# A change to a kernel

A Trainium2 kernel in raw Bass. Each change is traced through the code before it is run; then its result is given, and at the end why.

## The inputs

From the reference program:

~~~python
kernel_name = 'mk_conv_seq_d2_conv_nhwc256_r4_d8293d'
~~~

The reference program's inputs, by name, type and shape:

~~~text
x: float32 [16, 28, 28, 64]
L0_conv_ln1_g0: float32 [64]
L0_conv_ln1_b0: float32 [64]
L0_conv_qkv_w0: float32 [64, 192]
L0_conv_qkv_b0: float32 [192]
L0_conv_bias_tab0: float32 [169, 8]
L0_conv_proj_w0: float32 [64, 64]
L0_conv_proj_b0: float32 [64]
L0_conv_ln2_g0: float32 [64]
L0_conv_ln2_b0: float32 [64]
L0_conv_fc1_w0: float32 [64, 256]
L0_conv_fc1_b0: float32 [256]
L0_conv_fc2_w0: float32 [256, 64]
L0_conv_fc2_b0: float32 [64]
L0_conv_ln1_g1: float32 [64]
L0_conv_ln1_b1: float32 [64]
L0_conv_qkv_w1: float32 [64, 192]
L0_conv_qkv_b1: float32 [192]
L0_conv_bias_tab1: float32 [169, 8]
L0_conv_proj_w1: float32 [64, 64]
L0_conv_proj_b1: float32 [64]
L0_conv_ln2_g1: float32 [64]
L0_conv_ln2_b1: float32 [64]
L0_conv_fc1_w1: float32 [64, 256]
L0_conv_fc1_b1: float32 [256]
L0_conv_fc2_w1: float32 [256, 64]
L0_conv_fc2_b1: float32 [64]
L1_conv_gamma: float32 [1, 1, 1, 64]
L1_conv_beta: float32 [1, 1, 1, 64]
~~~

## The kernel

This version passes the check below. Parts that the changes do not touch are left out, as marked.

~~~python
import concourse.bass as bass
from concourse import mybir
from contextlib import ExitStack
F32 = mybir.dt.float32
F32R = mybir.dt.float32r
I32 = mybir.dt.int32
ACT = mybir.ActivationFunctionType
ALU = mybir.AluOpType
AX = mybir.AxisListType
IMAGES, SIDE, CH, HEADS, WS, SHIFT = 16, 28, 64, 8, 7, 3
HD = CH // HEADS
NTOK = WS * WS
WROW = SIDE // WS
PAIRS = IMAGES // 2
HALVES = 2 * PAIRS
WIN = 2 * WROW
TOK = WIN * NTOK
IMG_TOK = SIDE * SIDE
KROWS = 64 + NTOK
NROWS = 2 * NTOK
TILE = 4 * SIDE
TILES = IMG_TOK // TILE
PAIR_COLS = TILES * 128
LN_EPS = 1.001e-05
WH_EPS = 1e-05
WH_ITER = 5
GROUP = 16
THIRD = 3.0 / 8.0
MAGIC = float(0x5F3759DF)
NLINK = 8
TILES4 = 4
GWIN = WIN // 2
BANK = GWIN * 2 * NTOK
VECTORS = ['ln1_g', 'ln1_b', 'ln2_g', 'ln2_b', 'qkv_b', 'proj_b', 'fc2_b', 'fc1_b']
CON_AT, CON_COLS = {}, 0
# ... lines 36 to 40 left out
NRAW = 12 * CH
NVEC = 13
WGROUPS = ((0, 4), (4, 3))
XGROUPS = ((0, 1), (1, 4), (4, PAIRS))
def build(nc, x, par, gamma, beta, con, out):
    ctx = ExitStack()
    with ctx:
        def sb(name, shape, dt=F32):
            return ctx.enter_context(nc.sbuf_tensor(name, shape, dt))
        def sem(name):
            return ctx.enter_context(nc.semaphore(name))
        XW = [sb("XW0", [128, HALVES * TOK]), sb("XW1", [128, HALVES * TOK])]
# ... lines 53 to 56 left out
        XR = XW[0]
        conb = sb("conb", [128, CON_COLS])
        def con_view(name, rows=128):
            lo, n = CON_AT[name]
            return conb[0:rows, lo:lo + n]
# ... lines 62 to 83 left out
        G1, B1, G2, B2, QB, KB, VB, PB, F2B, FB = 0, 1, 2, 3, 4, 5, 6, 7, 8, 9
        vecb = sb("vecb", [128, 2, NVEC])
        P = []
# ... lines 87 to 103 left out
        kexp = sb("kexp", [128, 4, TOK])
        qexp = [sb(f"qexp{i}", [128, 4, TOK]) for i in range(2)]
        qsb = sb("qsb", [128, TOK])
        ksb = [sb(f"ksb{i}", [128, TOK]) for i in range(2)]
        vbd = [sb(f"vbd{i}", [KROWS, WIN * HEADS, 32]) for i in range(2)]
        nmax = sb("nmax", [KROWS, WIN, HEADS])
        nmaxw = sb("nmaxw", [KROWS, WIN, 2, HEADS], F32R)
# ... lines 111 to 114 left out
        dens = [nc.dram_tensor(f"dens{i}", (64, NTOK), F32, kind="Internal").ap() for i in range(2)]
# ... lines 116 to 138 left out
        psum = ctx.enter_context(nc.psum_tensor("psum", [128, 8, 512], F32))
        PS = [psum[:, i] for i in range(8)]
        SC = psum[:, 0:TILES4]
        bO, bA, bB, bX = PS[4], PS[5], PS[6], PS[7]
# ... lines 143 to 153 left out
        z_done, mz_done = sem("z_done"), sem("mz_done")
        w_link = sem("w_link")
        xc_ready, sq_done, var_ready, var_used, ln_link = (
            sem("xc_ready"), sem("sq_done"), sem("var_ready"), sem("var_used"), sem("ln_link"))
        xh_done, xl_done = sem("xh_done"), sem("xl_done")
        q_ready, k_ready, v_ready, s_ready, mxt_ready, st_ready, av_ready, proj_ready = (
            sem("q_ready"), sem("k_ready"), sem("v_ready"), sem("s_ready"), sem("mxt_ready"), sem("st_ready"),
            sem("av_ready"), sem("proj_ready"))
        q_done, k_done, v_done, exp_done, osb_done = (
            sem("q_done"), sem("k_done"), sem("v_done"), sem("exp_done"), sem("osb_done"))
        kexp_in, qexp_in = sem("kexp_in"), [sem(f"qexp_in{i}") for i in range(2)]
        max_done, nmaxw_done, rx_done, rec_done, res_done = (
            sem("max_done"), sem("nmaxw_done"), sem("rx_done"), sem("rec_done"), sem("res_done"))
# ... lines 167 to 173 left out
        relay_done = sem("relay_done")
        tt_ready, tt_done, cov_ready = sem("tt_ready"), sem("tt_done"), sem("cov_ready")
        w_pe, w_dve, w_pool = sem("w_pe"), sem("w_dve"), sem("w_pool")
        o_ready, o_done, s_out = sem("o_ready"), sem("o_done"), sem("s_out")
        def bias_of(p, table, blk, odd, grp, h4):
            t = p[table]
            rows = slice(0, KROWS)
            if table == "bn":
                rows, h4 = slice(64 * (h4 % 2), 64 * (h4 % 2) + NTOK), h4 // 2
            if blk:
                return t[rows, 1 if odd and grp else 0, h4, :, :]
            return t[rows, 0, h4, :, :].to_broadcast([rows.stop - rows.start, GWIN, 2 * NTOK])
        def xcols(blk, g):
            return XW[blk][:, bass.ds(g * TOK, TOK)]
        AHEAD = 3
        NSPLIT = HALVES - AHEAD
        NPREP = 6
        NCON, NPAR = 2, 3
        WSTEP = {n: i + 1 for i, n in enumerate(
# ... lines 193 to 195 left out
        PSTEP = {n: i + 1 for i, n in enumerate(
# ... lines 197 to 200 left out
        def _(sp):
            lo, n = CON_AT["ident"]
            sp.dma_start(conb[:, lo:lo + n], con["all"][:, lo:lo + n]).then_inc(s_ident, 16)
            for i, (b0, b1) in enumerate(XGROUPS):
                for b in range(b0, b1):
# ... lines 206 to 214 left out
            def spread_k(g1):
                sp.wait_ge(k_done, g1 + 1)
                if g1:
                    sp.wait_ge(s_ready, 2 * g1)
                for j in range(4):
                    sp.dma_start(kexp[j::4, j], ksb[g1 % 2][j::4, :]).then_inc(kexp_in, 16)
            def spread_q(g1):
                sp.wait_ge(q_done, g1 + 1)
                if g1 > 1:
                    sp.wait_ge(st_ready, 2 * (g1 - 1))
                for j in range(4):
                    sp.dma_start(qexp[g1 % 2][j::4, j], qsb[j::4, :]).then_inc(qexp_in[g1 % 2], 16)
            def gather(g, part):
                sp.wait_ge(osb_done, 2 * g + part + 1)
                if g:
                    sp.wait_ge(rec_done, 2 * g + part - 1)
                sp.dma_start(dpk[part][:, :], osb[part][HD::16, :].rearrange("q (j n) -> q j n", n=NTOK))\
                    .then_inc(den_in[part], 16)
            def to_rows(g, part):
                sp.wait_ge(rec_done, 2 * g + part + 1)
                if g:
                    sp.wait_ge(rec_in[part], 16 * g)
                sp.dma_start(dens[part], rpk[part][:, :]).then_inc(dens_in[part], 16)
            def from_rows(g, part):
                sp.wait_ge(dens_in[part], 16 * (g + 1))
                if g:
                    sp.wait_ge(att_done, 2 * g - 1 + part)
                sp.dma_start(rec[part][:, :], bass.AP(dens[part].tensor, 0, [[8 * NTOK, 8], [0, 16], [1, 8 * NTOK]]))\
                    .then_inc(rec_in[part], 16)
            sp.wait_ge(s_zero_x, 3)
            for blk in range(2):
                base = HALVES * blk
                for g1 in range(base, base + 2):
                    spread_k(g1)
                    spread_q(g1)
                for G in range(base, base + HALVES):
                    if G > base:
                        to_rows(G - 1, 0)
                        gather(G - 1, 1)
                        from_rows(G - 1, 0)
                        to_rows(G - 1, 1)
                        from_rows(G - 1, 1)
                    gather(G, 0)
                    if G + 2 < base + HALVES:
                        spread_k(G + 2)
                        spread_q(G + 2)
                G = base + HALVES - 1
                to_rows(G, 0)
                gather(G, 1)
                from_rows(G, 0)
                to_rows(G, 1)
                from_rows(G, 1)
            for b in range(PAIRS):
                sp.wait_ge(o_done, 2 * (b + 1))
                for w in range(2):
                    dst = out[b + PAIRS * w].rearrange("r q c -> (r q c)").rearrange("(p k) -> p k", p=TILE)
                    sp.dma_start(dst, pair_tok[b].rearrange("p (w k) -> p w k", w=2)[:, w, :]).then_inc(s_out, 16)
            sp.wait_ge(s_out, 16 * 2 * PAIRS)
        def pool_relay(pool, blk, b):
            src = XW[blk][:, bass.ds(b * 2 * TOK, 2 * TOK)].rearrange("p (i j r c) -> p i j r c", i=WROW, j=WROW, r=WS)
            if blk == 0:
# ... lines 276 to 306 left out
        def _(pool):
# ... lines 308 to 318 left out
            nc.gpsimd.memset(epsc[:, :], LN_EPS).then_inc(s_zero, 1)
            nc.gpsimd.memset(kexp[:, :, :], 0.0).then_inc(s_zero_x, 1)
            for i in range(2):
                nc.gpsimd.memset(qexp[i][:, :, :], 0.0).then_inc(s_zero_x, 1)
            pool.wait_ge(s_zero, 2)
            pool.wait_ge(s_zero_x, 3)
            for i in range(2):
                for w in range(2):
                    last = nc.gpsimd.memset(vbd[i][64 * w:64 * w + NTOK, :, 16 * w + HD:16 * w + HD + 1], 1.0)
            last.then_inc(s_zero, 1)
            def x_low(blk, g):
                pool.wait_ge(xh_done, NSPLIT * blk + g + 1)
                pool.wait_ge(xc_ready, HALVES * blk + g + AHEAD)
                nc.gpsimd.tensor_tensor(xl[:, :], xcols(blk, g + AHEAD), xh[:, :].bitcast(F32), ALU.subtract)\
                    .then_inc(xl_done, 1)
            def attn(g, part):
                pool.wait_ge(rec_in[part], 16 * (g + 1))
                pool.wait_ge(proj_ready, g)
                nc.gpsimd.tensor_tensor(
                    att[:, 4 * part:4 * part + 4, :], osb[part][:, :].rearrange("p (a n) -> p a n", a=4),
                    rec[part][:, :].rearrange("p (a n) -> p a n", a=4), ALU.mult).then_inc(att_done, 1)
            def step(base, g, first, split):
                if split:
                    x_low(base // HALVES, g)
                if not first:
                    attn(base + g - 1, 0)
                    attn(base + g - 1, 1)
            pool.wait_ge(s_con, 16 * NCON)
            for blk in range(2):
                base = HALVES * blk
                step(base, 0, True, True)
                step(base, 1, False, True)
                for it in range(1, PAIRS - 2):
                    for u in range(2):
                        step(base, it * 2 + u, False, True)
                for g in range(HALVES - 4, HALVES):
                    step(base, g, False, g + AHEAD < HALVES)
                attn(base + HALVES - 1, 0)
                attn(base + HALVES - 1, 1)
                if blk:
                    pool.wait_ge(w_dve, WSTEP["shift"])
                for it in range(0, PAIRS):
                    if blk == 0:
                        pool.wait_ge(mres_done, (it + 1) * 2)
                    pool_relay(pool, blk, it)
            pool.wait_ge(w_dve, WSTEP["trace"])
            nc.gpsimd.tensor_tensor(wcol[:, RSQ:RSQ + 1], wcol[:, TRACE:TRACE + 1], wcol[:, EXPO:EXPO + 1], ALU.pow)\
                .then_inc(w_pool, 1)
        @block.scalar
        def _(act):
# ... lines 369 to 371 left out
            act.dma_start(conb[:, mid:CON_COLS], con["all"][:, mid:CON_COLS]).then_inc(s_con, 16)
            act.dma_start(vecb[:, :, :].rearrange("p k v -> p (k v)"), par["vec"]).then_inc(s_par, 16)
            for k in range(2):
                act.dma_start(wraw[k], par["w"][k]).then_inc(s_par, 16)
# ... lines 376 to 379 left out
            def window_order(i):
                for b in range(*XGROUPS[i]):
                    dst = XW[0][:, b * IMG_TOK:(b + 1) * IMG_TOK]\
                        .rearrange("p (i j r c) -> p i r j c", i=WROW, j=WROW, r=WS)
                    for part, (t0, tn) in enumerate(WGROUPS):
                        n = 2 * b + part
                        act.wait_ge(s_tp, n + 1)
                        for t in range(tn):
                            src = PS[1 + n % 4][:, TILE * t:TILE * (t + 1)].rearrange("p (i r j) -> p i r j", i=WROW, r=WS)
                            last = nc.scalar.activation(dst[:, :, :, :, t0 + t], src, ACT.Copy)
                        last.then_inc(s_tpcp, 1)
            def square(g):
                act.wait_ge(xc_ready, g + 1)
                act.wait_ge(var_ready, g)
                nc.scalar.activation(sq[:, :], bX[:, 0:TOK], ACT.Square).then_inc(sq_done, 1)
            def variance(g, buf, first=False):
                act.wait_ge(var_ready, g + 1)
                if not first:
                    act.wait_ge(z_done, g - 1)
                nc.scalar.activation(lv[buf][:, :], bB[:, 0:TOK], ACT.Identity, bias=epsc[:, 0:1]).then_inc(var_used, 1)
            def x_high(blk, g):
                act.wait_ge(xc_ready, HALVES * blk + g + AHEAD)
                act.wait_ge(xl_done, NSPLIT * blk + g)
                nc.scalar.activation(xh[:, :], xcols(blk, g + AHEAD), ACT.Copy).then_inc(xh_done, 1)
            def evac_k(p, g1, buf, early=False):
                act.wait_ge(k_ready, g1 + 1)
                if not early:
                    act.wait_ge(st_ready, 2 * (g1 - 1))
                nc.scalar.activation(ksb[buf][:, :], bA[:, 0:TOK], ACT.Identity, bias=p["vec"][:, KB:KB + 1])\
                    .then_inc(k_done, 1)
            def evac_q(p, g1, buf, spread=None):
                act.wait_ge(q_ready, g1 + 1)
                act.wait_ge(s_ready, 2 * g1)
                if spread is not None:
                    act.wait_ge(qexp_in[1 - buf], 64 * spread)
                nc.scalar.activation(qsb[:, :], bB[:, 0:TOK], ACT.Identity, bias=p["vec"][:, QB:QB + 1])\
                    .then_inc(q_done, 1)
            def evac_v(g1, buf, prologue=False):
                act.wait_ge(v_ready, g1 + 1)
                if not prologue:
                    act.wait_ge(av_ready, 2 * (g1 - 1))
                for w in range(2):
                    nc.scalar.activation(vbd[buf][64 * w:64 * w + NTOK, :, 16 * w:16 * w + HD],
                                         bA[64 * w:64 * w + NTOK, :].rearrange("p (a d) -> p a d", d=HD),
                                         ACT.Copy).then_inc(v_done, 1)
            def expo(g, grp, first=False):
                act.wait_ge(st_ready, 2 * g + grp + 1)
                if not first:
                    act.wait_ge(av_ready, 2 * (g - 1) + grp + 1)
                for b in (0, 2):
                    nc.scalar.activation(pt[grp][:, b:b + 2, :], SC[0:KROWS, b:b + 2, 0:BANK], ACT.Exp)\
                        .then_inc(exp_done, 1)
            def o_copy(g, part, first=False):
                act.wait_ge(av_ready, 2 * g + part + 1)
                if not first:
                    act.wait_ge(att_done, 2 * (g - 1) + part + 1)
                nc.scalar.activation(osb[part][:, :], bO[:, 0:4 * NROWS], ACT.Copy).then_inc(osb_done, 1)
            def step(p, base, g, u, first, ahead, tail=None, pair=0):
                G = base + g
                f = first and base == 0
                expo(G, 0, f)
                if ahead > 1:
                    variance(G + 2, u)
                if not first:
                    o_copy(G - 1, 1, base == 0 and g == 1)
                if tail:
                    tail[0]()
                if ahead > 2:
                    x_high(base // HALVES, g)
                if ahead > 0:
                    evac_v(G + 1, 1 - u, f)
                expo(G, 1, f)
                if tail:
                    tail[1]()
                o_copy(G, 0, f)
                if ahead > 1:
                    evac_k(p, G + 2, u)
                    evac_q(p, G + 2, u, base // 2 + pair + 1)
                if ahead > 2:
                    square(G + 3)
            def start(p, base):
                evac_k(p, base, 0, True)
                evac_q(p, base, 0, base // 2 if base else None)
                evac_v(base, 0, True)
                if base:
                    square(base + 1)
                    act.wait_ge(mz_done, base)
                    variance(base + 1, 1)
                evac_k(p, base + 1, 1, True)
                evac_q(p, base + 1, 1, base // 2 + 1)
                square(base + 2)
            window_order(0)
# ... lines 472 to 477 left out
            window_order(2)
            act.wait_ge(s_tpcp, 2 * PAIRS)
            act.wait_ge(s_prep, NPREP)
            start(P[0], 0)
            for blk in range(2):
                base = HALVES * blk
                p = P[blk]
                if blk:
                    act.wait_ge(relay_done, 2)
                step(p, base, 0, 0, True, 3)
                if blk:
                    act.wait_ge(relay_done, PAIRS)
                step(p, base, 1, 1, False, 3)
                for it in range(1, PAIRS - 2):
                    for u in range(2):
                        step(p, base, it * 2 + u, u, False, 3, pair=it)
                def mstats(g, buf, first=False):
                    def msquare():
                        act.wait_ge(mxc, g + 1)
                        if not (blk == 0 and first and buf == 0):
                            act.wait_ge(mvar, g)
                        nc.scalar.activation(sq[:, :], mX[buf][:, 0:TOK], ACT.Square).then_inc(msq, 1)
                    def mvariance():
                        act.wait_ge(mvar, g + 1)
                        if first:
                            act.wait_ge(z_done, base + HALVES)
                        else:
                            act.wait_ge(mz_done, g - 1)
                        nc.scalar.activation(lv[buf][:, :], mV[:, 0:TOK], ACT.Identity, bias=epsc[:, 0:1])\
                            .then_inc(mvar_used, 1)
                    return msquare, mvariance
                def gelus(g, m, first=False):
                    for c in (2 * m, 2 * m + 1):
                        act.wait_ge(fc1_ready, 4 * g + c + 1)
                        if not first:
                            act.wait_ge(fc2_ready, g)
                        nc.scalar.activation(hid[c], mF1[c % 2][:, 0:TOK], ACT.Gelu,
                                             bias=p["vec"][:, FB + c:FB + c + 1]).then_inc(gelu_done, 1)
                def mstep(g, u, stats=None, first=False):
                    gelus(g, 0, first)
                    if stats:
                        stats[0]()
                    gelus(g, 1, first)
                    if stats:
                        stats[1]()
                def first_stats(u):
                    msquare, mvariance = mstats(base + u, u, True)
                    msquare()
                    mvariance()
# ... lines 527 to 538 left out
                    def next_variance():
                        act.wait_ge(mz_done, nxt - 1)
                        variance(nxt, 0, True)
# ... lines 542 to 558 left out
        def _(dve):
# ... lines 560 to 567 left out
            def chain(semaphore):
                count = [0]
                def link(ins):
                    count[0] += 1
                    ins.then_inc(semaphore, 1)
                    dve.wait_ge(semaphore, count[0])
                return link
            plink = chain(s_prep)
            def widen(k):
                for w in range(2):
                    r = slice(CH * w, CH * w + CH)
                    for lo, name in ((0, "wq"), (CH, "wk")):
                        last = nc.vector.tensor_copy(
                            P[k][name][r, :].rearrange("p (a w g) -> p a w g", w=2, g=2)[:, :, w, :],
                            wraw[k][r, lo:lo + CH].rearrange("p (a g) -> p a g", g=2))
                last.then_inc(s_wide, 1)
# ... lines 584 to 612 left out
            def table_copies(k):
                dve.wait_ge(s_turn, k + 1)
                for i in range(2):
                    r = slice(64 * i, 64 if i == 0 else KROWS)
                    nc.vector.tensor_copy(tabn[k][r, :].rearrange("p (j g m) -> p g j m", j=2, g=2),
                                          PS[0][r, 0:HEADS * NTOK].rearrange("p (m g j i) -> p i g j m", g=2, j=2, i=2)
                                          [:, i, :, :, ::-1])
                tlink(nc.vector.tensor_copy(tabt[k][:, :].rearrange("p (a g m) -> p g a m", a=TILES4, g=2),
                                            PS[5][0:KROWS, 0:HEADS * NTOK].rearrange("p (m g a) -> p g a m", g=2, a=TILES4)))
# ... lines 622 to 626 left out
                def windows(a, rows, banks=TILES4):
                    return a.rearrange("p (a b m) -> p a b m", a=banks, b=1).to_broadcast([rows, banks, n, 2 * NTOK])
                def heads(a, h=HEADS):
                    return a.rearrange("p (h m) -> p h m", h=h)
# ... lines 631 to 645 left out
                def ln(ins):
                    n[0] += 1
                    ins.then_inc(link, 1)
                    if n[0] in after:
                        after[n[0]]()
                    dve.wait_ge(link, NLINK * g + n[0])
# ... lines 652 to 662 left out
            def anorm(g, buf, after={}, first=False):
                norm(g, buf, bX, var_used, ln_link, z_done,
                     lambda: None if first else dve.wait_ge(v_ready, g - 1), after)
            def rowmax(g1, grp):
                dve.wait_ge(s_ready, 2 * g1 + grp + 1)
                for b in (0, 2):
                    nc.vector.tensor_reduce(
                        nmax[:, GWIN * grp:GWIN * grp + GWIN, :].rearrange("p w (g a) -> p a w g", g=2)[:, b:b + 2],
                        SC[0:KROWS, b:b + 2, 0:BANK].rearrange("p a (w g m) -> p a w g m", w=GWIN, g=2),
                        AX.X, ALU.max, negate=True).then_inc(max_done, 1)
            def split_max(g1):
                dve.wait_ge(max_done, 4 * (g1 + 1))
                dve.wait_ge(mxt_ready, g1)
                for w in range(2):
                    nc.vector.tensor_scalar(nmaxw[:, :, w, :], nmax[:, :, :], wmask[:, w:w + 1], None, ALU.mult)\
                        .then_inc(nmaxw_done, 1)
            def spread_max(g1):
                dve.wait_ge(mxt_ready, g1 + 1)
                dve.wait_ge(st_ready, 2 * g1)
                nc.vector.tensor_tensor(
                    rx[:, :, :], bB[:, 0:NTOK].rearrange("p (a n) -> p a n", a=1).to_broadcast([128, HEADS, NTOK]),
                    slot[:, :].rearrange("p (s a) -> p s a", a=1).to_broadcast([128, HEADS, NTOK]),
                    ALU.mult).then_inc(rx_done, 1)
            def recip(g, part, first=False):
                dve.wait_ge(den_in[part], 16 * (g + 1))
                if not first:
                    dve.wait_ge(dens_in[part], 16 * g)
                nc.vector.reciprocal(rpk[part][:, :], dpk[part][:, :]).then_inc(rec_done, 1)
            def residual(p, blk, base, g):
                dve.wait_ge(proj_ready, base + g + 1)
                nc.vector.scalar_tensor_tensor(xcols(blk, g), bA[:, 0:TOK], p["vec"][:, PB:PB + 1], xcols(blk, g),
                                               ALU.add, ALU.add).then_inc(res_done, 1)
            def step(p, blk, base, g, u, ahead):
                G = base + g
                first = g == 0
                if not first:
                    recip(G - 1, 0, blk == 0 and g == 1)
                def after_third():
                    if ahead > 0:
                        rowmax(G + 1, 0)
                    if not first:
                        recip(G - 1, 1, blk == 0 and g == 1)
                def after_sixth():
                    if ahead > 0:
                        rowmax(G + 1, 1)
                        split_max(G + 1)
                    if g > 1:
                        residual(p, blk, base, g - 2)
                if ahead > 1:
                    anorm(G + 2, u, {3: after_third, 6: after_sixth})
                else:
                    after_third()
                    after_sixth()
                if ahead > 0:
                    spread_max(G + 1)
            def start(base):
                if base:
                    dve.wait_ge(fc1_ready, 4 * base)
                    anorm(base + 1, 1, {3: lambda: rowmax(base, 0), 6: lambda: rowmax(base, 1)})
                else:
                    for grp in range(2):
                        rowmax(base, grp)
                split_max(base)
                spread_max(base)
# ... lines 727 to 743 left out
                def mnorm(g, buf, after={}, first=False):
                    norm(g, buf, mX[buf], mvar_used, mlink, mz_done,
                         lambda: dve.wait_ge(v_ready, base + HALVES) if first else dve.wait_ge(fc1_ready, 4 * (g - 1)),
                         after)
                def mresidual(g):
                    dve.wait_ge(fc2_ready, base + g + 1)
                    nc.vector.scalar_tensor_tensor(xcols(blk, g), mF2[:, 0:TOK], p["vec"][:, F2B:F2B + 1],
                                                   xcols(blk, g), ALU.add, ALU.add).then_inc(mres_done, 1)
# ... lines 752 to 796 left out
            def wdone(ins, name):
                ins.then_inc(w_dve, 1)
                done.append(name)
                assert WSTEP[name] == len(done)
                dve.wait_ge(w_dve, WSTEP[name])
            done = ["sum0", "shift"]
            N = float(IMAGES * IMG_TOK)
# ... lines 804 to 836 left out
            wdone(nc.vector.scalar_tensor_tensor(
                wfin[:, :].rearrange("p (w c) -> p w c", w=2), psig[:, 0, :].rearrange("p (w c) -> p w c", w=2),
                wcol[:, RSQ:RSQ + 1], gam[:, :].rearrange("p (a c) -> p a c", a=1).to_broadcast([128, 2, CH]),
                ALU.mult, ALU.mult), "wfin")
            dve.wait_ge(w_pe, PSTEP["bias"])
            wdone(nc.vector.tensor_copy(biasb[:, :], PS[6][0:TILE, 0:128]), "biasb")
            for b in range(PAIRS):
# ... lines 844 to 852 left out
        def _(pe):
            def mm(o, a, b, start=True, stop=True, **k):
                return nc.tensor.matmul(o, a, b, start=start, stop=stop, **k)
            def f_xc(blk, g):
                mm(bX[:, 0:TOK], centre[:, :], xcols(blk, g - HALVES * blk)).then_inc(xc_ready, 1)
            def f_xc_split(blk, g):
                pe.wait_ge(xl_done, NSPLIT * blk + g + 1)
                mm(bX[:, 0:TOK], centre_r[:, :], xh[:, :], True, False)
                mm(bX[:, 0:TOK], centre_r[:, :], xl[:, :], False, True).then_inc(xc_ready, 1)
            def f_var(g):
                pe.wait_ge(sq_done, g + 1)
                mm(bB[:, 0:TOK], avg64[:, :], sq[:, :]).then_inc(var_ready, 1)
            def f_qk(p, g1, buf):
                pe.wait_ge(z_done, g1 + 1)
                mm(bA[:, 0:TOK], p["wk"][:, :], z[buf][:, :]).then_inc(k_ready, 1)
                pe.wait_ge(rx_done, g1)
                mm(bB[:, 0:TOK], p["wq"][:, :], z[buf][:, :]).then_inc(q_ready, 1)
            def f_v(p, buf):
                for w in range(WIN):
                    for im in range(2):
                        r = slice(64 * im, 64 * im + 64)
                        last = mm(bA[64 * im:64 * im + NTOK, w * CH:(w + 1) * CH],
                                  z[buf][r, w * NTOK:(w + 1) * NTOK], p["wv2"][r, :])
                last.then_inc(v_ready, 1)
            def head_scores(still, moving, grp):
                for win in range(GWIN):
                    cols = slice((GWIN * grp + win) * NTOK, (GWIN * grp + win + 1) * NTOK)
                    for h4 in range(TILES4):
                        r = slice(32 * h4, 32 * h4 + 32)
                        for w in range(2):
                            last = mm(SC[64 * w:64 * w + NTOK, h4, 2 * NTOK * win:2 * NTOK * (win + 1)],
                                      still[r, cols], moving[r, 2 * w:2 * w + 2, cols], False, win == GWIN - 1)
                return last
            def scores(p, blk, odd, g1, grp, free=None):
                for h4 in range(TILES4):
                    if free and h4 % 2 == 0:
                        pe.wait_ge(*free(h4 // 2))
                    mm(SC[0:KROWS, h4, 0:BANK], dup_r[64 * (h4 % 2):64 * (h4 % 2) + NTOK, 0:KROWS], bias_of(p, "bn", blk, odd, grp, h4),
                       True, False)
                if grp == 0:
                    pe.wait_ge(kexp_in, 64 * (g1 + 1))
                    pe.wait_ge(q_done, g1 + 1)
                head_scores(qsb, kexp, grp).then_inc(s_ready, 1)
            def maxt(g1):
                pe.wait_ge(nmaxw_done, 2 * (g1 + 1))
                mm(bB[:, 0:50], nmaxw[:, :, :, :].rearrange("p a w h -> p (a w h)"), fold_r[:, :])\
                    .then_inc(mxt_ready, 1)
            def scores_t(p, blk, odd, g, grp, buf, pair, free=None):
                if grp == 0:
                    pe.wait_ge(rx_done, g + 1)
                for h4 in range(TILES4):
                    if free and h4 % 2 == 0:
                        pe.wait_ge(*free(h4 // 2))
                    mm(SC[0:KROWS, h4, 0:BANK], dup_r[0:KROWS, 0:KROWS], bias_of(p, "bt", blk, odd, grp, h4), True, False)
                    mm(SC[0:KROWS, h4, 0:BANK], sel_r[:, TILES4 * grp + h4, 0:KROWS],
                       rx[:, :, :].rearrange("p s n -> p (s n)"), False, False)
                if grp == 0:
                    pe.wait_ge(qexp_in[buf], 64 * (PAIRS * blk + pair + 1))
                head_scores(ksb[buf], qexp[buf], grp).then_inc(st_ready, 1)
            def pv(g, grp, buf, first=False):
                pe.wait_ge(exp_done, 4 * g + 2 * grp + 2)
                if grp == 0:
                    pe.wait_ge(v_done, 2 * g + 2)
                if not first:
                    pe.wait_ge(osb_done, 2 * g + grp)
                for win in range(GWIN):
                    for hg in range(2):
                        for h4 in range(TILES4):
                            c0 = (2 * win + hg) * NTOK
                            last = mm(bO[32 * h4:32 * h4 + 32, c0:c0 + NTOK],
                                      vbd[buf][:, (GWIN * grp + win) * HEADS + 4 * hg + h4, :],
                                      pt[grp][:, h4, c0:c0 + NTOK])
                last.then_inc(av_ready, 1)
            def proj(p, g):
                pe.wait_ge(att_done, 2 * g + 2)
                for hh in range(2):
                    last = mm(bA[:, 0:TOK], p["wph"][:, hh, :], att[:, :, hh * NTOK:(hh + 1) * NTOK], hh == 0, hh == 1)
                last.then_inc(proj_ready, 1)
            def step(p, blk, g, u, ahead, tail=None, pair=0):
                G = HALVES * blk + g
                first = g == 0
                nb = 1 - u
                scores_t(p, blk, u, G, 0, u, pair, None if first else lambda i: (exp_done, 4 * G - 1 + i))
                if ahead > 1:
                    pe.wait_ge(q_done, G + 2)
                    f_var(G + 2)
                if not first:
                    pv(G - 1, 1, nb)
                if ahead > 0:
                    scores(p, blk, nb, G + 1, 0, lambda i: (exp_done, 4 * G + 1 + i))
                    f_v(p, nb)
                    scores(p, blk, nb, G + 1, 1, lambda i: (max_done, 4 * G + 5 + i))
                if tail:
                    tail[0]()
                if g > 1:
                    pe.wait_ge(v_done, 2 * G + 4 if ahead > 0 else 2 * G + 2)
                    proj(p, G - 2)
                scores_t(p, blk, u, G, 1, u, pair,
                         (lambda i: (max_done, 4 * G + 7 + i)) if ahead > 0 else lambda i: (exp_done, 4 * G + 1 + i))
                if tail:
                    tail[1]()
                pv(G, 0, u, first and blk == 0)
                if ahead > 0:
                    if ahead > 1:
                        pe.wait_ge(var_used, G + 3)
                    maxt(G + 1)
                if ahead > 1:
                    if g > 1:
                        pe.wait_ge(res_done, G - 1)
                    else:
                        pe.wait_ge(v_done, 2 * G + 4)
                    f_qk(p, G + 2, u)
                if ahead > 2:
                    f_xc_split(blk, g)
            def start(blk):
                base, p = HALVES * blk, P[blk]
                pe.wait_ge(k_done, base + 1)
                f_v(p, 0)
                if blk:
                    f_xc(blk, base + 1)
                    pe.wait_ge(q_done, base + 1)
                    f_var(base + 1)
                pe.wait_ge(s_btab, blk + 1)
                if blk:
                    pe.wait_ge(mres_done, base)
                scores(p, blk, 0, base, 0)
                scores(p, blk, 0, base, 1, lambda i: (max_done, 4 * base + 1 + i))
                if blk:
                    pe.wait_ge(var_used, base + 2)
                pe.wait_ge(q_done, base + 1)
                maxt(base)
                pe.wait_ge(v_done, 2 * base + 2)
                f_qk(p, base + 1, 1)
                if blk:
                    pe.wait_ge(relay_done, 2)
                f_xc(blk, base + 2)
            def to_channels(i):
                pe.wait_ge(s_xin[i], 16 * 2 * (XGROUPS[i][1] - XGROUPS[i][0]))
                for b in range(*XGROUPS[i]):
                    src = pair_tok[b].rearrange("p (t k) -> p t k", k=128)
                    for part, (t0, tn) in enumerate(WGROUPS):
                        n = 2 * b + part
                        if n >= 4:
                            pe.wait_ge(s_tpcp, n - 3)
                        for t in range(tn):
                            last = nc.tensor.transpose(PS[1 + n % 4][:, TILE * t:TILE * (t + 1)], src[:, t0 + t, :],
                                                       ident[0:TILE, 0:TILE])
                        last.then_inc(s_tp, 1)
# ... lines 1001 to 1050 left out
            for blk in range(2):
                base = HALVES * blk
                p = P[blk]
                def m_xc(g, buf, first=False):
                    if not first:
                        pe.wait_ge(mz_done, base + g - 1)
                    mm(mX[buf][:, 0:TOK], centre[:, :], xcols(blk, g)).then_inc(mxc, 1)
                def m_var(g, first=False):
                    pe.wait_ge(msq, base + g + 1)
                    if not first:
                        pe.wait_ge(mvar_used, base + g)
                    mm(mV[:, 0:TOK], avg64[:, :], sq[:, :]).then_inc(mvar, 1)
                def fc1(g, c, buf, first):
                    if c == 0:
                        pe.wait_ge(mz_done, base + g + 1)
                    if not (first and c < 2):
                        pe.wait_ge(gelu_done, 4 * (base + g) + c - 1)
                    mm(mF1[c % 2][:, 0:TOK], p["f1"][:, c, :], z[buf][:, :]).then_inc(fc1_ready, 1)
                def fc2(g, c, first):
                    if c == 0 and not first:
                        pe.wait_ge(mres_done, base + g)
                    pe.wait_ge(gelu_done, 4 * (base + g) + c + 1)
                    last = mm(mF2[:, 0:TOK], p["f2"][:, c, :], hid[c], c == 0, c == 3)
                    if c == 3:
                        last.then_inc(fc2_ready, 1)
# ... lines 1076 to 1092 left out
                def mstats(g, u):
                    return [lambda: m_xc(g, u), lambda: m_var(g)]
                step(p, blk, 0, 0, 3)
                if blk:
                    pe.wait_ge(relay_done, PAIRS)
                step(p, blk, 1, 1, 3)
                for it in range(1, PAIRS - 2):
                    for u in range(2):
# ... lines 1101 to 1103 left out
                G = base + HALVES - 1
# ... lines 1105 to 1109 left out
                def late_proj(g):
                    pe.wait_ge(res_done, g)
                    proj(p, g)
                def shift_sum():
                    if blk:
                        pe.wait_ge(w_dve, WSTEP["sum0"])
                        pe.wait_ge(osb_done, 4 * HALVES)
                        mm(PS[4][:, 0:1], dup[:, :], wcol[:, SUM0:SUM0 + 1]).then_inc(w_pe, 1)
# ... lines 1118 to 1123 left out
                    def next_xc():
                        pe.wait_ge(relay_done, 1)
                        pe.wait_ge(mvar_used, HALVES)
                        f_xc(1, HALVES)
                    def next_var():
                        pe.wait_ge(mz_done, HALVES - 1)
                        f_var(HALVES)
# ... lines 1131 to 1136 left out
            def moments(b, part):
                t0, tn = WGROUPS[part]
                pe.wait_ge(tt_done, 2 * b + part + 1)
                for t in range(tn):
                    for w in range(2):
                        last = mm(PS[7][CH * w:CH * w + CH, 0:CH + 1], tsb[part][:, t, w, 0:CH], tsb[part][:, t, w, :],
                                  b == 0 and part == 0 and t == 0, b == PAIRS - 1 and part == 1 and t == tn - 1)
                last.then_inc(cov_ready, 1)
# ... lines 1145 to 1235 left out
def kernel(**inputs):
# ... lines 1237 to 1241 left out
    def put(name, a):
        a = _np.ascontiguousarray(a)
        arrays[name] = a
        return nc.dram_tensor(name, a.shape, mybir.dt.from_np(a.dtype), kind="ExternalInput").ap()
    x = put("x_dram", inputs["x"])
    def param(name, k):
        return _np.asarray(inputs[f"L0_conv_{name}{k}"])
# ... lines 1249 to 1264 left out
    out = nc.dram_tensor("out_dram", (IMAGES, SIDE, SIDE, CH), F32, kind="ExternalOutput").ap()
# ... lines 1266 to 1269 left out
~~~

## The check

Each version is built for the chip and then run in the instruction-level simulator with its race detector on. The run must end, and the outputs must be finite and agree with the reference within bounds. A version can fail by a data race, a semaphore race, a deadlock, NaN or inf, wrong values, a read of memory that it has not written, or a refusal by the build. The simulator fills memory that was never written with NaN and refuses most reads of bytes that still belong to an earlier tile.

## Change 1, to the kernel above

~~~diff
--- before.py
+++ after.py
@@ -104,7 +104,7 @@
         kexp = sb("kexp", [128, 4, TOK])
         qexp = [sb(f"qexp{i}", [128, 4, TOK]) for i in range(2)]
         qsb = sb("qsb", [128, TOK])
-        ksb = [sb(f"ksb{i}", [128, TOK]) for i in range(2)]
+        ksb = [sb(f"ksb{i}", [128, TOK]) for i in range(3)]
         vbd = [sb(f"vbd{i}", [KROWS, WIN * HEADS, 32]) for i in range(2)]
         nmax = sb("nmax", [KROWS, WIN, HEADS])
         nmaxw = sb("nmaxw", [KROWS, WIN, 2, HEADS], F32R)
@@ -186,7 +186,7 @@
         def xcols(blk, g):
             return XW[blk][:, bass.ds(g * TOK, TOK)]
         AHEAD = 3
-        NSPLIT = HALVES - AHEAD
+        NSPLIT = HALVES - AHEAD - 1
         NPREP = 6
         NCON, NPAR = 2, 3
         WSTEP = {n: i + 1 for i, n in enumerate(
@@ -217,7 +217,7 @@
                 if g1:
                     sp.wait_ge(s_ready, 2 * g1)
                 for j in range(4):
-                    sp.dma_start(kexp[j::4, j], ksb[g1 % 2][j::4, :]).then_inc(kexp_in, 16)
+                    sp.dma_start(kexp[j::4, j], ksb[g1 % 3][j::4, :]).then_inc(kexp_in, 16)
             def spread_q(g1):
                 sp.wait_ge(q_done, g1 + 1)
                 if g1 > 1:
@@ -249,15 +249,15 @@
                     spread_q(g1)
                 for G in range(base, base + HALVES):
                     if G > base:
+                        gather(G - 1, 1)
                         to_rows(G - 1, 0)
-                        gather(G - 1, 1)
                         from_rows(G - 1, 0)
                         to_rows(G - 1, 1)
                         from_rows(G - 1, 1)
-                    gather(G, 0)
                     if G + 2 < base + HALVES:
                         spread_k(G + 2)
                         spread_q(G + 2)
+                    gather(G, 0)
                 G = base + HALVES - 1
                 to_rows(G, 0)
                 gather(G, 1)
@@ -327,7 +327,7 @@
                     last = nc.gpsimd.memset(vbd[i][64 * w:64 * w + NTOK, :, 16 * w + HD:16 * w + HD + 1], 1.0)
             last.then_inc(s_zero, 1)
             def x_low(blk, g):
-                pool.wait_ge(xh_done, NSPLIT * blk + g + 1)
+                pool.wait_ge(xh_done, NSPLIT * blk + g)
                 pool.wait_ge(xc_ready, HALVES * blk + g + AHEAD)
                 nc.gpsimd.tensor_tensor(xl[:, :], xcols(blk, g + AHEAD), xh[:, :].bitcast(F32), ALU.subtract)\
                     .then_inc(xl_done, 1)
@@ -337,22 +337,17 @@
                 nc.gpsimd.tensor_tensor(
                     att[:, 4 * part:4 * part + 4, :], osb[part][:, :].rearrange("p (a n) -> p a n", a=4),
                     rec[part][:, :].rearrange("p (a n) -> p a n", a=4), ALU.mult).then_inc(att_done, 1)
-            def step(base, g, first, split):
-                if split:
-                    x_low(base // HALVES, g)
-                if not first:
+            def step(base, g):
+                if g:
                     attn(base + g - 1, 0)
                     attn(base + g - 1, 1)
+                if g + 1 + AHEAD < HALVES:
+                    x_low(base // HALVES, g + 1)
             pool.wait_ge(s_con, 16 * NCON)
             for blk in range(2):
                 base = HALVES * blk
-                step(base, 0, True, True)
-                step(base, 1, False, True)
-                for it in range(1, PAIRS - 2):
-                    for u in range(2):
-                        step(base, it * 2 + u, False, True)
-                for g in range(HALVES - 4, HALVES):
-                    step(base, g, False, g + AHEAD < HALVES)
+                for g in range(HALVES):
+                    step(base, g)
                 attn(base + HALVES - 1, 0)
                 attn(base + HALVES - 1, 1)
                 if blk:
@@ -398,14 +393,16 @@
                     act.wait_ge(z_done, g - 1)
                 nc.scalar.activation(lv[buf][:, :], bB[:, 0:TOK], ACT.Identity, bias=epsc[:, 0:1]).then_inc(var_used, 1)
             def x_high(blk, g):
+                if blk:
+                    act.wait_ge(relay_done, (g + AHEAD) // 2 + 1)
                 act.wait_ge(xc_ready, HALVES * blk + g + AHEAD)
-                act.wait_ge(xl_done, NSPLIT * blk + g)
+                act.wait_ge(xl_done, NSPLIT * blk + g - 1)
                 nc.scalar.activation(xh[:, :], xcols(blk, g + AHEAD), ACT.Copy).then_inc(xh_done, 1)
-            def evac_k(p, g1, buf, early=False):
+            def evac_k(p, g1, early=False):
                 act.wait_ge(k_ready, g1 + 1)
                 if not early:
-                    act.wait_ge(st_ready, 2 * (g1 - 1))
-                nc.scalar.activation(ksb[buf][:, :], bA[:, 0:TOK], ACT.Identity, bias=p["vec"][:, KB:KB + 1])\
+                    act.wait_ge(st_ready, 2 * (g1 - 2))
+                nc.scalar.activation(ksb[g1 % 3][:, :], bA[:, 0:TOK], ACT.Identity, bias=p["vec"][:, KB:KB + 1])\
                     .then_inc(k_done, 1)
             def evac_q(p, g1, buf, spread=None):
                 act.wait_ge(q_ready, g1 + 1)
@@ -438,34 +435,35 @@
                 G = base + g
                 f = first and base == 0
                 expo(G, 0, f)
-                if ahead > 1:
+                if first:
                     variance(G + 2, u)
-                if not first:
+                else:
                     o_copy(G - 1, 1, base == 0 and g == 1)
                 if tail:
                     tail[0]()
-                if ahead > 2:
-                    x_high(base // HALVES, g)
                 if ahead > 0:
                     evac_v(G + 1, 1 - u, f)
+                if ahead > 2:
+                    square(G + 3)
+                    variance(G + 3, 1 - u)
+                if ahead > 1:
+                    evac_k(p, G + 2, f)
+                    evac_q(p, G + 2, u, (G + 1) // 2 + 1)
+                if g + 1 + AHEAD < HALVES:
+                    x_high(base // HALVES, g + 1)
                 expo(G, 1, f)
                 if tail:
                     tail[1]()
                 o_copy(G, 0, f)
-                if ahead > 1:
-                    evac_k(p, G + 2, u)
-                    evac_q(p, G + 2, u, base // 2 + pair + 1)
-                if ahead > 2:
-                    square(G + 3)
             def start(p, base):
-                evac_k(p, base, 0, True)
+                evac_k(p, base, True)
                 evac_q(p, base, 0, base // 2 if base else None)
                 evac_v(base, 0, True)
                 if base:
                     square(base + 1)
                     act.wait_ge(mz_done, base)
                     variance(base + 1, 1)
-                evac_k(p, base + 1, 1, True)
+                evac_k(p, base + 1, True)
                 evac_q(p, base + 1, 1, base // 2 + 1)
                 square(base + 2)
             window_order(0)
@@ -482,11 +480,7 @@
             for blk in range(2):
                 base = HALVES * blk
                 p = P[blk]
-                if blk:
-                    act.wait_ge(relay_done, 2)
                 step(p, base, 0, 0, True, 3)
-                if blk:
-                    act.wait_ge(relay_done, PAIRS)
                 step(p, base, 1, 1, False, 3)
                 for it in range(1, PAIRS - 2):
                     for u in range(2):
@@ -695,25 +689,21 @@
             def step(p, blk, base, g, u, ahead):
                 G = base + g
                 first = g == 0
-                if not first:
+                if first:
+                    anorm(G + 2, u, {3: lambda: rowmax(G + 1, 0)})
+                else:
                     recip(G - 1, 0, blk == 0 and g == 1)
-                def after_third():
                     if ahead > 0:
                         rowmax(G + 1, 0)
-                    if not first:
-                        recip(G - 1, 1, blk == 0 and g == 1)
-                def after_sixth():
-                    if ahead > 0:
-                        rowmax(G + 1, 1)
-                        split_max(G + 1)
-                    if g > 1:
-                        residual(p, blk, base, g - 2)
-                if ahead > 1:
-                    anorm(G + 2, u, {3: after_third, 6: after_sixth})
-                else:
-                    after_third()
-                    after_sixth()
+                    recip(G - 1, 1, blk == 0 and g == 1)
+                if g > 1:
+                    residual(p, blk, base, g - 2)
                 if ahead > 0:
+                    rowmax(G + 1, 1)
+                    split_max(G + 1)
+                if ahead > 2:
+                    anorm(G + 3, 1 - u, {4: lambda: spread_max(G + 1)})
+                elif ahead > 0:
                     spread_max(G + 1)
             def start(base):
                 if base:
@@ -856,16 +846,16 @@
             def f_xc(blk, g):
                 mm(bX[:, 0:TOK], centre[:, :], xcols(blk, g - HALVES * blk)).then_inc(xc_ready, 1)
             def f_xc_split(blk, g):
-                pe.wait_ge(xl_done, NSPLIT * blk + g + 1)
+                pe.wait_ge(xl_done, NSPLIT * blk + g)
                 mm(bX[:, 0:TOK], centre_r[:, :], xh[:, :], True, False)
                 mm(bX[:, 0:TOK], centre_r[:, :], xl[:, :], False, True).then_inc(xc_ready, 1)
             def f_var(g):
                 pe.wait_ge(sq_done, g + 1)
                 mm(bB[:, 0:TOK], avg64[:, :], sq[:, :]).then_inc(var_ready, 1)
-            def f_qk(p, g1, buf):
+            def f_qk(p, g1, buf, free=None):
                 pe.wait_ge(z_done, g1 + 1)
                 mm(bA[:, 0:TOK], p["wk"][:, :], z[buf][:, :]).then_inc(k_ready, 1)
-                pe.wait_ge(rx_done, g1)
+                pe.wait_ge(*(free or (rx_done, g1)))
                 mm(bB[:, 0:TOK], p["wq"][:, :], z[buf][:, :]).then_inc(q_ready, 1)
             def f_v(p, buf):
                 for w in range(WIN):
@@ -908,7 +898,7 @@
                        rx[:, :, :].rearrange("p s n -> p (s n)"), False, False)
                 if grp == 0:
                     pe.wait_ge(qexp_in[buf], 64 * (PAIRS * blk + pair + 1))
-                head_scores(ksb[buf], qexp[buf], grp).then_inc(st_ready, 1)
+                head_scores(ksb[g % 3], qexp[buf], grp).then_inc(st_ready, 1)
             def pv(g, grp, buf, first=False):
                 pe.wait_ge(exp_done, 4 * g + 2 * grp + 2)
                 if grp == 0:
@@ -933,37 +923,49 @@
                 first = g == 0
                 nb = 1 - u
                 scores_t(p, blk, u, G, 0, u, pair, None if first else lambda i: (exp_done, 4 * G - 1 + i))
-                if ahead > 1:
+                if first:
                     pe.wait_ge(q_done, G + 2)
                     f_var(G + 2)
-                if not first:
+                else:
                     pv(G - 1, 1, nb)
                 if ahead > 0:
+                    pe.wait_ge(k_done, G + 2)
+                    f_v(p, nb)
                     scores(p, blk, nb, G + 1, 0, lambda i: (exp_done, 4 * G + 1 + i))
-                    f_v(p, nb)
+                if ahead > 2:
+                    pe.wait_ge(z_done, G + 3)
+                    if first:
+                        if blk:
+                            pe.wait_ge(relay_done, AHEAD // 2 + 1)
+                        f_xc(blk, G + AHEAD)
+                    else:
+                        f_xc_split(blk, g)
+                if g > 1:
+                    pe.wait_ge(v_done, 2 * G + 4 if ahead > 0 else 2 * G + 2)
+                    proj(p, G - 2)
+                if ahead > 0:
                     scores(p, blk, nb, G + 1, 1, lambda i: (max_done, 4 * G + 5 + i))
                 if tail:
                     tail[0]()
-                if g > 1:
-                    pe.wait_ge(v_done, 2 * G + 4 if ahead > 0 else 2 * G + 2)
-                    proj(p, G - 2)
-                scores_t(p, blk, u, G, 1, u, pair,
-                         (lambda i: (max_done, 4 * G + 7 + i)) if ahead > 0 else lambda i: (exp_done, 4 * G + 1 + i))
-                if tail:
-                    tail[1]()
-                pv(G, 0, u, first and blk == 0)
-                if ahead > 0:
-                    if ahead > 1:
+                if ahead > 2:
+                    if first:
                         pe.wait_ge(var_used, G + 3)
-                    maxt(G + 1)
+                    f_var(G + 3)
                 if ahead > 1:
                     if g > 1:
                         pe.wait_ge(res_done, G - 1)
                     else:
                         pe.wait_ge(v_done, 2 * G + 4)
-                    f_qk(p, G + 2, u)
-                if ahead > 2:
-                    f_xc_split(blk, g)
+                    f_qk(p, G + 2, u, (var_used, G + 4) if ahead > 2 else (rx_done, G + 1))
+                scores_t(p, blk, u, G, 1, u, pair,
+                         (lambda i: (max_done, 4 * G + 7 + i)) if ahead > 0 else lambda i: (exp_done, 4 * G + 1 + i))
+                if tail:
+                    tail[1]()
+                if ahead > 0:
+                    if ahead > 1:
+                        pe.wait_ge(q_done, G + 3)
+                    maxt(G + 1)
+                pv(G, 0, u, first and blk == 0)
             def start(blk):
                 base, p = HALVES * blk, P[blk]
                 pe.wait_ge(k_done, base + 1)
@@ -1093,8 +1095,6 @@
                 def mstats(g, u):
                     return [lambda: m_xc(g, u), lambda: m_var(g)]
                 step(p, blk, 0, 0, 3)
-                if blk:
-                    pe.wait_ge(relay_done, PAIRS)
                 step(p, blk, 1, 1, 3)
                 for it in range(1, PAIRS - 2):
                     for u in range(2):
~~~

### Trace

1. The diff in order.
- `ksb` goes from two buffers to three, and its index becomes `g % 3` in `spread_k`, `evac_k` and `head_scores`.
- `NSPLIT` goes from 13 to 12. The waits on `xh_done`, `xl_done` and `relay_done` shift.
- SP: `gather(G-1, 1)` moves before `to_rows(G-1, 0)`, and `gather(G, 0)` moves after the spreads.
- Pool: `step` runs both `attn` calls, then `x_low(g+1)`.
- ACT: `square` and `variance` for G+3, `evac_k`, `evac_q` and `x_high(g+1)` come before `expo(G,1)`. The `evac_q` count is now `(G+1)//2+1`.
- DVE: `anorm(G+3)` runs in step G and carries `spread_max(G+1)` at link 4.
- PE: `f_v` comes before `scores`. `f_xc`, `proj`, `f_var(G+3)` and `f_qk` come before `scores_t(G,1)`, and `maxt` comes before `pv`. Banks bA, bB, bX, bO and SC are touched.
- Two blanket `relay_done` waits go, on PE and on ACT.

2. Do the split counts agree? `x_high` and `x_low` run for g+1 = 1..12, since g+4 < 16. `f_xc_split` runs for g = 1..12 if g=12 has `ahead` 3. The old `NSPLIT` of 13 requires exactly that. In block 0, x_low(1) gives `xl_done` 1 and f_xc_split(1) waits 1. The last pair is 12 and 12. In block 1, f_xc_split(1) waits 13. The counts agree.

3. Are `xh` and `xl` overwritten early? x_high(g+1) waits `xc_ready` G+4, the increment of step G's f_xc or f_xc_split. It also waits `xl_done` g, so x_low(g) has read `xh`. x_low(g+1) waits the same `xc_ready` and its own `xh_done`. Closed.

4. `ksb`: evac_k(G+2) writes slot (G+2)%3 = (G-1)%3. It waits `st_ready, 2*(g1-2)` = 2G, which is scores_t(G-1,1), that slot's last reader. The spread from the slot was complete before scores(G-1) passed `kexp_in`. Block 0, step 0 writes slot 2 for the first time. In block 1, head 18 writes slot 0 (head 15's) after `st_ready` 32. Heads 16 and 17 write slots 1 and 2, last held by heads 13 and 14, which the previous block has finished. The growth is 1568 bytes per partition; the total cannot be formed.

5. `qsb` and `qexp`: at G=1, `(G+1)//2+1` = 2, and buffer 0 has had spreads 0 and 2. At G=0 it is 1, buffer 1's spread 1. At G=17 it is 10: eight even heads from block 0 plus 16 and 18. So evac_q(G+2) waits for every DMA of spread_q(G+1), and `s_ready, 2*g1` covers the PE reads. A later spread on that semaphore needs a later `q_done`, so no other increment can fill the wait.

6. Bank bB in step G. scores_t(G,0) waits `rx_done` G+1, so spread_max(G) has read maxt(G). Then f_var(G+3) writes, and q waits `var_used` G+4. maxt(G+1) waits `q_done` G+3. In step 0 two variances occur; `pe.wait_ge(var_used, G + 3)` separates them. At g=13 the q write waits `rx_done` G+1 = 14, the increment of spread_max(13). At g=14 nothing is left undrained. bB is ordered.

7. Bank bA. f_v(G+1) waits `k_done` G+2. proj(G-2) waits `v_done` 2G+4. k of G+2 waits `res_done` G-1, or `v_done` in steps 0 and 1. At g=15, proj(13) needs residual(12) finished. spread_max(15) follows residual(12) on DVE, and scores_t(15,0) waited for its `rx_done`. Closed.

8. Bank bX and `sq`. f_xc(G+3) waits `z_done` G+3, so anorm(G+2) has left bX. square(G+3) waits `var_ready` G+3, which frees `sq`. The DVE read follows `var_used`, which follows square. `z[1-u]` is rewritten by anorm(G+3) only after `v_ready` G+2, the f_v(G+1) read. `lv` is covered by `z_done, g - 1` = G+2.

9. SC: scores(G+1,0) waits `exp_done` 4G+1 and 4G+2. scores(G+1,1) waits `max_done` 4G+5 and 4G+6, scores_t(G,1) waits 4G+7 and 4G+8, and the next scores_t waits `exp_done` 4G+3 and 4G+4. Each pair of banks is drained before reuse.

10. Can the new orders form a cycle? At G=5, ACT runs expo(5,0), o_copy(4,1), evac_v(6), square(8), variance(8), k, q, x_high, expo(5,1). PE supplies pv(4,1), f_v(6), f_xc_split(5), f_var(8), f_qk(7), scores_t(5,1) in that order. f_var needs scores(6,1) first, hence rowmax(6,0), which waits for scores(6,0). f_qk needs residual(3), which follows proj(3), already issued. DVE's hook waits maxt(6), which needs evac_q(7) and split_max(6); neither needs anorm(8) to end. No cycle.

11. SP at G=5: gather(4,1) needs o_copy(4,1), early in ACT step 5. to_rows(4,1) needs recip(4,1), which needs scores(6,0); that uses spread_k(6), issued in iteration 4. spread_k(7) needs evac_k(7), independent of later SP work. gather(5,0) needs pv(5,0), whose `q_done` and maxt waits do not need this gather. Pool's attn(4,1) precedes x_low(6), which PE first needs in step 6. The `dpk` reuse at gather(4,1) is covered by `rec_done` 8.

12. First step: anorm(2) needs variance(2), then rowmax(1,0) as its hook. PE issues scores(1,0) before it waits `z_done` 3. This closes.

13. Removed relay waits: half 3 is in pair 1, and f_xc waits `AHEAD // 2 + 1` = 2. x_high(1) reads half 4, pair 2, and waits 3; x_high(12) reads half 15 and waits 8. x_low follows through `xh_done`. Residual on half 0 descends from attention on relayed data. `pool_relay` is partly left out; the old waits of 1 for half 0 and 2 for half 2 fit one increment per pair.

14. Tails: PE's `tail[0]` now follows `proj`, which for `ahead > 0` waits `v_done` 2G+4, while ACT runs its `tail[0]` before evac_v(G+1). Would a tail at g=14 deadlock? It would if ACT's hook waits on `mxc` from that same PE hook. At g=15 `proj` waits only 2G+2, already met, and `evac_v` is absent. The calls that pass `tail` are left out, so this cannot be charged from printed lines.

15. The hook at link 4: `rx` was read by scores_t(G,1), and spread_max waits `st_ready` 2(G+1). `norm` is partly left out; the passing code hooks at 3 and 6, so link 4 exists.

16. Forecast: the printed semaphores balance at first, middle and last trips. The riskiest new access is f_var(G+3) into bB before the q product, closed by the `rx_done` wait in scores_t(G,0) and `(var_used, G + 4)`. What remains is the unseen tail call, whose failure would be a deadlock. A pass is expected.

Verdict before the run: it passes the check (chance of passing: 74 in 100).

### Result

The version passed the check. It also gave the right result on a Trainium2 chip.

## Why change 1 passed

A near version failed with a data race:

~~~text
RaceCondition: Single-core race (core 0)
WRITE(qsb) without proper synchronization with prior op READ(qsb) that updates qexp_in0 to 80, but this WRITE only waited on qexp_in0 >= 64. The prior op is SDMA packets on HWDGE queue of SP (qSPDynamicHW) engines 0,1,2,3,4,5,6,7,8,9,10,11,12,13,14,15 (#51 on engine 0).
Prior Instruction I-113 :  SP DMACopy wait:S[st_ready]>=2 out=[dt.float32@qexp0_set:[[6272, 32], [1, 392]]] in=[dt.float32@qsb_set:[[1568, 32], [1, 392]]] queue=qSPDynamicHW mode=Copy oob_is_err=True cce_op=AluOpType.bypass single_packet=False ant_dge_precooked=False  update:S[qexp_in0]+=16
[cut]
~~~

From that version to this one:

~~~diff
--- before.py
+++ after.py
@@ -449,5 +449,5 @@
                 if ahead > 1:
                     evac_k(p, G + 2, f)
-                    evac_q(p, G + 2, u, base // 2 + pair + 1)
+                    evac_q(p, G + 2, u, (G + 1) // 2 + 1)
                 if g + 1 + AHEAD < HALVES:
                     x_high(base // HALVES, g + 1)
@@ -853,11 +853,8 @@
                 pe.wait_ge(sq_done, g + 1)
                 mm(bB[:, 0:TOK], avg64[:, :], sq[:, :]).then_inc(var_ready, 1)
-            def f_qk(p, g1, buf, var=None):
+            def f_qk(p, g1, buf, free=None):
                 pe.wait_ge(z_done, g1 + 1)
                 mm(bA[:, 0:TOK], p["wk"][:, :], z[buf][:, :]).then_inc(k_ready, 1)
-                if var is None:
-                    pe.wait_ge(rx_done, g1)
-                else:
-                    pe.wait_ge(var_used, var)
+                pe.wait_ge(*(free or (rx_done, g1)))
                 mm(bB[:, 0:TOK], p["wq"][:, :], z[buf][:, :]).then_inc(q_ready, 1)
             def f_v(p, buf):
@@ -960,5 +957,5 @@
                     else:
                         pe.wait_ge(v_done, 2 * G + 4)
-                    f_qk(p, G + 2, u, G + 4 if ahead > 2 else None)
+                    f_qk(p, G + 2, u, (var_used, G + 4) if ahead > 2 else (rx_done, G + 1))
                 scores_t(p, blk, u, G, 1, u, pair,
                          (lambda i: (max_done, 4 * G + 7 + i)) if ahead > 0 else lambda i: (exp_done, 4 * G + 1 + i))
~~~

The fragile place is `qsb`, one buffer rewritten for every head. `evac_q` now runs before `expo(G, 1, f)`, and `act.wait_ge(qexp_in[1 - buf], 64 * spread)` must cover all four DMAs of `spread_q(G + 1)`.

At G=1, `qexp_in0` counts heads 0 and 2, so 128 is needed. `(G + 1) // 2 + 1` is 2 and gives 128.

The near version used `base // 2 + pair + 1`. With the default `pair=0` that is 1, so the wait was for 64. In the message, I-113 waits `S[st_ready]>=2`, which is `spread_q(2)`. It reads `qsb` and takes `qexp_in0` to 80. The write is `evac_q` of head 3: `evac_q` is the printed writer of `qsb`, and head 3 is the next write after `spread_q(2)`.

The short formula misses one spread on every odd step: at G=3 it asks 128 where 192 is due. Even steps agree.

The other lines that differ concern a separate fault, which the message does not report. Without `var`, the near `f_qk` waited `rx_done` for `g1`, which is 15 at G=13. That count comes from `spread_max(14)`, which needs `maxt(14)`, and PE issues `maxt(14)` only after this wait. The new `(rx_done, G + 1)` asks for 14, which is already met.

It also stood in the starting kernel. There `evac_q` followed `o_copy(G, 0, f)`, whose `att_done` wait depends, through `attn` and `rec_in`, on `to_rows` and `from_rows` issued after `spread_q(G + 1)`. That chain likely protected it. The move in `step` took the cover away.

The deciding rule is in the code and the message: a compute instruction that rewrites a buffer waits for the full count of the last SP DMA that reads it, unless another chain of waits already covers that read.

The trace in hindsight. The forecast was right. Step 5 decided it: it recomputed `(G+1)//2+1` at G=1 and G=17, giving 2 and 10, and named every DMA of `spread_q(G+1)` as covered. Step 6 checked the second repaired wait, `rx_done` 14 at g=13. The final step ranks the bB write as riskiest, while the near failure was on `qsb`, which step 5 had already closed. Steps 13, 14 and 15 rested partly on left-out lines: the relay increments, the calls that pass `tail`, and `norm`. The pass settles for the checker that the tail order does not deadlock, that a link 4 hook runs and that the relay counts suffice. The chip run gave the right result.

To carry over. When a write to a single buffer moves earlier on its engine, recompute its DMA wait count for odd and even steps, since a later wait on the old path may have been hiding a count that was one spread short.
